# A change to a kernel

A Trainium2 kernel in raw Bass. Each change is traced through the code before it is run; then its result is given, and at the end why.

## The inputs

The reference program's inputs, by name, type and shape:

~~~text
dense_ctx: float32 [2048, 16]
ids: int32 [2048, 40]
tbl_0: float32 [1000, 32]
tbl_1: float32 [12500, 32]
tbl_2: float32 [1250, 32]
tbl_3: float32 [1250, 32]
tbl_4: float32 [12500, 32]
tbl_5: float32 [125000, 32]
tbl_6: float32 [125000, 32]
tbl_7: float32 [125000, 32]
tbl_8: float32 [12500, 32]
tbl_9: float32 [1250, 32]
tbl_10: float32 [1000, 32]
tbl_11: float32 [12500, 32]
tbl_12: float32 [12500, 32]
tbl_13: float32 [12500, 32]
tbl_14: float32 [125000, 32]
tbl_15: float32 [125000, 32]
tbl_16: float32 [1250, 32]
tbl_17: float32 [125000, 32]
tbl_18: float32 [12500, 32]
tbl_19: float32 [12500, 32]
tbl_20: float32 [12500, 32]
tbl_21: float32 [12500, 32]
tbl_22: float32 [1250, 32]
tbl_23: float32 [1250, 32]
tbl_24: float32 [1000, 32]
tbl_25: float32 [12500, 32]
tbl_26: float32 [12500, 32]
tbl_27: float32 [1250, 32]
tbl_28: float32 [1250, 32]
tbl_29: float32 [12500, 32]
tbl_30: float32 [1000, 32]
tbl_31: float32 [12500, 32]
tbl_32: float32 [12500, 32]
tbl_33: float32 [12500, 32]
tbl_34: float32 [1000, 32]
tbl_35: float32 [12500, 32]
tbl_36: float32 [1250, 32]
tbl_37: float32 [1250, 32]
tbl_38: float32 [1000, 32]
tbl_39: float32 [1000, 32]
W_top1: float32 [796, 512]
b_top1: float32 [512]
W_top2: float32 [512, 256]
b_top2: float32 [256]
W_top3: float32 [256, 1]
L0_rec_bilinear_matrices: float32 [780, 32, 32]
~~~

## The kernel

This version passes the check below. Lines that stand in the diff are not repeated here, as marked.

~~~python
import numpy as np
import concourse.bass as bass
import concourse.mybir as mybir
from contextlib import ExitStack
F32 = mybir.dt.float32
F16 = mybir.dt.float16
BF16 = mybir.dt.bfloat16
I32 = mybir.dt.int32
ALU = mybir.AluOpType
ACT = mybir.ActivationFunctionType
P = 128
FIELDS, DIM = 40, 32
BATCH, DENSE = 2048, 16
H1, H2 = 512, 256
CF = P // DIM
CHUNKS = FIELDS // CF
PAIRS = FIELDS * (FIELDS - 1) // 2
ROWS = [256, 512, 512, 512, 256]
OFF = [sum(ROWS[:o]) for o in range(len(ROWS))]
BLOCKS = len(ROWS)
NB = max(ROWS)
SUBS = NB // P
assert sum(ROWS) == BATCH
CHUNK_OF_STEP = [CHUNKS - 1 - c for c in range(CHUNKS)]
UNITS = [(a, J) for a in CHUNK_OF_STEP for J in range(CHUNKS - 1, a - 1, -1)]
NU = len(UNITS)
FIRST_UNIT = [UNITS.index((a, CHUNKS - 1)) for a in CHUNK_OF_STEP]
UPT = 8
ZT = (NU + UPT - 1) // UPT
DENSE_SLOT = UPT - 1
assert NU % UPT == UPT - 1 and DENSE == CF * CF
def slot_runs():
    runs = []
    for t in range(ZT):
        ks = range(t * UPT, min(NU, (t + 1) * UPT))
        for a in CHUNK_OF_STEP:
            js = [UNITS[k][1] for k in ks if UNITS[k][0] == a]
            if js:
                first = min(k for k in ks if UNITS[k][0] == a) - t * UPT
                runs.append((t, a, min(js), max(js), first))
    return runs
RUNS = slot_runs()
SLOT = {(a, J): slot + J - lo for _, a, lo, hi, slot in RUNS for J in range(lo, hi + 1)}
def rows_of(k):
    a, J = UNITS[k]
    return range(CF - 1) if a == J else range(CF)
def half_rows(ks, h):
    return [r for r in range(2 * h, 2 * h + 2) if any(r in rows_of(k) for k in ks)]
CYCLES, FIRST_CYCLE = [], []
for _o in range(BLOCKS):
    _k = 0
    FIRST_CYCLE.append(len(CYCLES))
    while _k < NU:
        _ks = [_k]
        while (len(_ks) * ROWS[_o] < NB and _ks[-1] + 1 < NU and (_ks[-1] + 1) % UPT
               and UNITS[_ks[-1] + 1][0] == UNITS[_k][0]):
            _ks.append(_ks[-1] + 1)
        CYCLES.append((_o, _ks))
        _k += len(_ks)
G = len(CYCLES)
FIRST_CYCLE.append(G)
CYCLE_OF = {(o, k): g for g, (o, ks) in enumerate(CYCLES) for k in ks}
def pair(i, j):
    return i * (FIELDS - 1) - i * (i - 1) // 2 + (j - i - 1)
W_WIDTH = [P * (CHUNKS - a) for a in CHUNK_OF_STEP]
W_START = [sum(W_WIDTH[:c]) for c in range(CHUNKS)]
W_COLS = sum(W_WIDTH)
W1_LOADS = []
for _t, _a, _lo, _hi, _slot in RUNS:
    for _i in range(CF * _a, CF * _a + CF):
        _j = max(CF * _lo, _i + 1)
        if _j < CF * _hi + CF:
            W1_LOADS.append((_t, DIM * (_i - CF * _a) + CF * _slot + _j - CF * _lo, pair(_i, _j), CF * _hi + CF - _j))
for _r in range(CF):
# ... lines 75 to 98 stand in the diff
        _cycles = max(1, _share * _n // (NU - 2)) if _job else _share * _n // (NU - 2)
        if _job:
            place(_job, _parts, FIRST_CYCLE[_o] + _at, _cycles)
        _at += _cycles
    assert _at <= _n
for _j in range(RESULTS):
    JOBS.append(("mlp", BLOCKS - 1, _j))
JOB = {job: n for n, job in enumerate(JOBS)}
# ... lines 107 to 131 stand in the diff
            return ctx.enter_context(nc.sbuf_tensor(name, shape, dt))
        def ps(name, shape):
            return ctx.enter_context(nc.psum_tensor(name, shape, F32))
        def sem(name):
            return ctx.enter_context(nc.semaphore(name))
        NL = len(LOOKED)
# ... lines 138 to 144 stand in the diff
        ones = sb("ones", [KP, ONES, CF, NB], BF16)
        rows = sb("rows", [P, R_SLOTS, SUBS, CF, DIM])
# ... lines 147 to 155 stand in the diff
        W3 = sb("W3", [P, H2 // P])
        b1 = sb("b1", [P, H1 // P])
        b2 = sb("b2", [P, H2 // P])
# ... lines 159 to 164 stand in the diff
        idx_rows = nc.dram_tensor("idx_rows", (NL, BATCH), F16).ap()
        U = ps("U", [P, 2 * U_SLOTS, NB])
        bank_z = ps("bank_z", [P, NB])
        misc = ps("misc", [P, NB])
        ids_loaded = sem("ids_loaded")
        W_zeroed, stage_zeroed, W1_zeroed = sem("W_zeroed"), sem("stage_zeroed"), sem("W1_zeroed")
# ... lines 171 to 181 stand in the diff
        turned, turn_kept = sem("turned"), sem("turn_kept")
        W_landed = [sem(f"W_landed{c}") for c in range(CHUNKS)]
        mlp_loaded = sem("mlp_loaded")
        U_made, multiplied, summed = sem("U_made"), sem("multiplied"), sem("summed")
        z_kept = sem("z_kept")
        mlp_full, misc_kept = sem("mlp_full"), sem("misc_kept")
        y_stored = sem("y_stored")
# ... lines 189 to 196 stand in the diff
        @block.sync
        def _(sp):
            sp.dma_start(idx[:], ids.rearrange("(t p) f -> p t f", p=P)).then_inc(ids_loaded, 16)
            def load_W(c):
                for r in range(CF):
                    i = CF * CHUNK_OF_STEP[c] + r
                    if i < FIELDS - 1:
                        sp.dma_start(W[r * DIM:(r + 1) * DIM, W_START[c] + (r + 1) * DIM:W_START[c] + W_WIDTH[c]
                                       ].rearrange("d (j e) -> d j e", e=DIM),
# ... lines 206 to 220 stand in the diff
                for t in range(ROWS[o] // P):
                    sp.dma_start(dense[:, t, :, CF * DENSE_SLOT:],
                                 dense_ctx[OFF[o] + t * P:OFF[o] + t * P + P, :].rearrange("p (r s) -> p r s", s=CF)
                                 ).then_inc(dense_loaded, 16)
            def store_y(o):
                sp.wait_ge(misc_kept, JOB[("mlp", o, RESULTS - 1)] + 1)
# ... lines 227 to 248 stand in the diff
            sp.dma_start(W2[:], W_top2.rearrange("(m p) n -> p m n", p=P)).then_inc(mlp_loaded, 16)
            with nc.allow_non_contiguous_dma(reason="biases and output column, a few values"):
# ... lines 251 to 265 stand in the diff
        def _(pool):
            nc.gpsimd.memset(ident[:], 0.0).then_inc(ident_made, 1)
            nc.gpsimd.iota(row_of_i[:], pattern=[[1, KC]], base=0, channel_multiplier=KC).then_inc(row_of_made, 1)
            pool.wait_ge(ident_made, 1)
            nc.gpsimd.affine_select(out=ident[:], in_=ident[:], compare_op=ALU.not_equal, fill=1.0, base=0,
                                    pattern=[[-1, P]], channel_multiplier=1).then_inc(ident_made, 1)
            pool.wait_ge(ids_loaded, 16)
# ... lines 273 to 279 stand in the diff
                            out=rows[:, n % R_SLOTS, t, f, :], out_offset=None, in_=tables[field][:, :],
                            in_offset=bass.IndirectOffsetOnAxis(
                                ap=idx[:, OFF[o] // P + t, field:field + 1], axis=0),
# ... lines 283 to 294 stand in the diff
                if at >= Z_SLOTS:
                    before = (at - Z_SLOTS) // ZT
                    act.wait_ge(mlp_full, before * RESULTS + H1 // P)
                nc.scalar.activation(z[:, at % Z_SLOTS, 0:ROWS[o]], bank_z[:, 0:ROWS[o]], ACT.Copy
                                     ).then_inc(z_kept, 1)
            def keep_turn(o, c):
                n, N = TURN[(o, c)], ROWS[o]
                at = 2 * (U_USE[("turn", o, c)] % U_SLOTS)
# ... lines 303 to 322 stand in the diff
                act.wait_ge(mlp_full, o * RESULTS + j + 1)
                if j < H1 // P:
                    done = nc.scalar.activation(h1[:, j, 0:N], bank[:, 0:N], ACT.Relu, bias=b1[:, j:j + 1])
                elif j < RESULTS - 1:
                    m = j - H1 // P
                    done = nc.scalar.activation(h2[:, m, 0:N], bank[:, 0:N], ACT.Relu, bias=b2[:, m:m + 1])
                else:
                    if o:
                        act.wait_ge(y_stored, o * 16)
# ... lines 332 to 342 stand in the diff
                    if ks[-1] % UPT == UPT - 1 or ks[-1] == NU - 1:
# ... lines 344 to 349 stand in the diff
                            keep_look(o, j)
                        else:
                            keep_mlp(o, j, misc)
                for o, c in TURN_AT[g]:
                    keep_turn(o, c)
            for j in range(RESULTS):
# ... lines 356 to 394 stand in the diff
                N, R = ROWS[o], len(half_rows(ks, h))
                at = 2 * (U_USE[("half", g, h)] % U_SLOTS)
                if 2 * g + h >= P_SLOTS:
                    dve.wait_ge(summed, (2 * g + h - P_SLOTS) // 2 + 1)
                dve.wait_ge(U_made, 2 * g + h + 1)
                slots = [x_slot(o, UNITS[k][1]) for k in ks]
                m = 0
                while m < len(ks):
                    n = 1
                    while m + n < len(ks) and slots[m + n] == slots[m] + n:
                        n += 1
                    last = nc.vector.tensor_tensor(
                        prod[:, (2 * g + h) % P_SLOTS, 0:R, m * N:(m + n) * N].rearrange("p r (m n) -> p r m n", m=n),
                        U[:, at:at + R, m * N:(m + n) * N].rearrange("p r (m n) -> p r m n", m=n),
# ... lines 409 to 442 stand in the diff
                last.then_inc(ones_used, 1)
            def wait_U(user):
                n = U_USE[user]
                if n >= U_SLOTS:
                    prior = U_USERS[n - U_SLOTS]
                    if prior[0] == "half":
                        pe.wait_ge(multiplied, 2 * prior[1] + prior[2] + 1)
                    else:
                        pe.wait_ge(turn_kept, TURN[prior[1:]] + 1)
                return 2 * (n % U_SLOTS)
            def turn(o, c):
                n = TURN[(o, c)]
# ... lines 455 to 461 stand in the diff
                last.then_inc(turned, 1)
            def project(g):
                o, ks = CYCLES[g]
# ... lines 465 to 474 stand in the diff
                second = wait_U(("half", g, 1))
                for h, at in enumerate((first, second)):
                    for m, k in enumerate(ks):
                        at_W = W_START[c] + (UNITS[k][1] - a) * P
                        for r in half_rows(ks, h):
                            last = nc.tensor.matmul(U[:, at + r % 2, m * N:(m + 1) * N],
                                                    W[r * DIM:(r + 1) * DIM, at_W:at_W + P],
                                                    x_T[r * DIM:(r + 1) * DIM, x_slot(o, a), 0:N],
                                                    start=True, stop=True, skip_group_check=True)
                    last.then_inc(U_made, 1)
# ... lines 485 to 491 stand in the diff
                    slot = SLOT[UNITS[k]]
                    sel = select[:, CF * (UPT - 1 - slot):CF * (UPT - 1 - slot) + DIM]
                    for r in rows_of(k):
                        users = [q for q in range(t * UPT, min(NU, t * UPT + UPT)) if r in rows_of(q)]
                        last = nc.tensor.matmul(bank_z[r * DIM:(r + 1) * DIM, 0:N], sel,
                                                prod[:, (2 * g + r // 2) % P_SLOTS, r % 2, m * N:(m + 1) * N],
                                                start=(k == users[0]), stop=(k == users[-1] and t < ZT - 1),
                                                skip_group_check=True)
                if ks[-1] == NU - 1:
                    pe.wait_ge(dense_loaded, 16 * sum(ROWS[:o + 1]) // P)
                    for h in range(N // P):
                        for r in range(CF):
                            last = nc.tensor.matmul(bank_z[r * DIM:(r + 1) * DIM, h * P:(h + 1) * P],
                                                    dense[:, h, r, :], ident[:], start=False, stop=True,
                                                    skip_group_check=True)
                last.then_inc(summed, 1)
            def mlp(o, j, t, bank):
                N, depth = ROWS[o], MLP_DEPTH[j]
                if o == 0 and j == 0 and t == 0:
                    pe.wait_ge(mlp_loaded, 16 * MLP_LOADS)
                if j == 0:
                    pe.wait_ge(z_kept, o * ZT + t + 1)
                for q in range(CF if j < RESULTS - 1 else 1):
                    if j < H1 // P:
                        lhs = W1[:, t, j * P + q * DIM:j * P + (q + 1) * DIM]
                        rhs = z[:, (o * ZT + t) % Z_SLOTS, 0:N]
                    elif j < RESULTS - 1:
                        m = j - H1 // P
                        lhs = W2[:, t, m * P + q * DIM:m * P + (q + 1) * DIM]
                        rhs = h1[:, t, 0:N]
                    else:
                        lhs, rhs = W3[:, t:t + 1], h2[:, t, 0:N]
                    res = bank[q * DIM:(q + 1) * DIM, 0:N] if j < RESULTS - 1 else bank[0:1, 0:N]
                    last = nc.tensor.matmul(res, lhs, rhs, start=(t == 0), stop=(t == depth - 1),
                                            skip_group_check=True)
                if t == depth - 1:
# ... lines 528 to 539 stand in the diff
                    project(g + 1)
                if g >= 1:
                    sum_up(g - 1)
                for kind, o, j, i in MISC_AT[g]:
                    if kind == "look":
                        look(o, j, i)
                    else:
                        if i == 0:
                            pe.wait_ge(misc_kept, JOB[(kind, o, j)])
                        mlp(o, j, i, misc)
                for o, c in TURN_AT[g]:
                    turn(o, c)
            sum_up(G - 1)
            o, n = BLOCKS - 1, JOB[("mlp", BLOCKS - 1, 0)]
            pe.wait_ge(misc_kept, n)
            for t in range(ZT):
                for j in range(H1 // P):
                    mlp(o, j, t, misc if j == 0 else U[:, j - 1, :])
            for t in range(H1 // P):
                pe.wait_ge(misc_kept, n + t + 1)
                for j in (4, 5):
                    mlp(o, j, t, U[:, j - 1, :])
            for t in range(H2 // P):
                pe.wait_ge(misc_kept, n + 4 + t + 1)
                mlp(o, 6, t, U[:, 5, :])
def kernel(**inputs):
    import concourse.bacc as bacc
    from concourse.bass_utils import run_bass_kernel_spmd
    nc = bacc.Bacc("TRN2", target_bir_lowering=False, num_devices=1)
    arrays, args = {}, {}
    for name, value in inputs.items():
        a = np.ascontiguousarray(value)
        arrays["in_" + name] = a
        args[name] = nc.dram_tensor("in_" + name, a.shape, mybir.dt.from_np(a.dtype), kind="ExternalInput").ap()
    out = nc.dram_tensor("out_y", (BATCH, 1), F32, kind="ExternalOutput").ap()
    dlrm_tower(nc, args["dense_ctx"], args["ids"], [args[f"tbl_{f}"] for f in range(FIELDS)], args["W_top1"],
               args["b_top1"], args["W_top2"], args["b_top2"], args["W_top3"], args["L0_rec_bilinear_matrices"], out)
    r = run_bass_kernel_spmd(nc, [arrays], core_ids=[0])
    return r.results[0]["out_y"]
~~~

## The check

Each version is built for the chip and then run in the instruction-level simulator with its race detector on. The run must end, and the outputs must be finite and agree with the reference within bounds. A version can fail by a data race, a semaphore race, a deadlock, NaN or inf, wrong values, a read of memory that it has not written, or a refusal by the build. The simulator fills memory that was never written with NaN and refuses most reads of bytes that still belong to an earlier tile.

## Change 1, to the kernel above

~~~diff
--- before.py
+++ after.py
@@ -75,24 +75,49 @@
     W1_LOADS.append((ZT - 1, DIM * _r + CF * DENSE_SLOT, PAIRS + CF * _r, CF))
 MLP_LOADS = len(W1_LOADS) + 4
 KC, KP = 10, 125
-LOOKED = [36, 37, 38, 39, 0, 2, 3]
-GROUPS = [(9, [36, 37, 38, 39]), (0, [0, 2, 3])]
-VOCAB = {36: 1250, 37: 1250, 38: 1000, 39: 1000, 0: 1000, 2: 1250, 3: 1250}
-GATHERED = [[f for f in range(CF) if CF * a + f not in LOOKED] for a in CHUNK_OF_STEP]
-GROUP_OF_STEP = {CHUNK_OF_STEP.index(a): q for q, (a, _) in enumerate(GROUPS)}
+GROUPS = [[36, 37, 38, 39], [0, 9, 2, 3], [28, 30, 34, 27], [16, 24, 22, 23]]
+LOOKED = [f for fs in GROUPS for f in fs]
+VOCAB = {0: 1000, 24: 1000, 30: 1000, 34: 1000, 38: 1000, 39: 1000, 2: 1250, 3: 1250, 9: 1250, 16: 1250,
+         22: 1250, 23: 1250, 27: 1250, 28: 1250, 36: 1250, 37: 1250}
+LOOKS = [[2, 3, 1]] + [[0, 2, 3, 1] if o <= 1 else [0, 1] for o in range(1, BLOCKS)]
+LOOKED_IN = [[f for q in LOOKS[o] for f in GROUPS[q]] for o in range(BLOCKS)]
+GATHERED = [[[f for f in range(CF) if CF * a + f not in LOOKED_IN[o]] for a in CHUNK_OF_STEP] for o in range(BLOCKS)]
+REACH = [4, 1, 2, 1]
+def runs(places):
+    found = []
+    for p in places:
+        if found and p == found[-1][1] + 1 and p - found[-1][0] < REACH[found[-1][0]]:
+            found[-1][1] = p
+        else:
+            found.append([p, p])
+    return found
+def looked_runs(q):
+    found = []
+    for s, field in enumerate(GROUPS[q]):
+        J, f = divmod(field, CF)
+        if (found and found[-1][0] == J and found[-1][1] + found[-1][3] == f
+                and found[-1][3] < min(REACH[found[-1][1]], REACH[found[-1][2]])):
+            found[-1][3] += 1
+        else:
+            found.append([J, f, s, 1])
+    return found
 MLP_DEPTH = [ZT] * (H1 // P) + [H1 // P] * (H2 // P) + [H2 // P]
 RESULTS = len(MLP_DEPTH)
-JOBS = [("look", 0, 0)]
+JOBS = [("look", 0, q) for q in LOOKS[0][:2]]
 MISC_AT = {g: [] for g in range(-1, G)}
 def place(job, parts, first, cycles):
     JOBS.append(job)
     for i in range(parts):
         MISC_AT[first + i * cycles // parts].append(job + (i,))
 def shares(o):
-    found = [(("mlp", o - 1, j), ZT, 7) for j in range(H1 // P)] if o else [(None, 0, 28)]
-    found.append((("look", o, 1), KC, 8))
-    found += [(("mlp", o - 1, j), MLP_DEPTH[j], w) for j, w in ((4, 4), (5, 4), (6, 1))] if o else [(None, 0, 9)]
-    return found + ([(("look", o + 1, 0), KC, 8)] if o + 1 < BLOCKS else [])
+    wide = o + 1 < BLOCKS and 2 in LOOKS[o + 1]
+    if o:
+        found = [(("mlp", o - 1, j), ZT, 5 if wide else 6) for j in range(H1 // P)]
+        found[2:2] = [(("look", o, 1), KC, 7 if wide else 6)]
+        found += [(("mlp", o - 1, j), MLP_DEPTH[j], w) for j, w in ((4, 3), (5, 3), (6, 1))]
+    else:
+        found = [(None, 0, 10), (("look", o, 1), KC, 9), (None, 0, 5)]
+    return found + ([(("look", o + 1, q), KC, 6 if wide else 8) for q in LOOKS[o + 1][:-1]] if o + 1 < BLOCKS else [])
 for _o in range(BLOCKS):
     _at, _n = 0, FIRST_CYCLE[_o + 1] - FIRST_CYCLE[_o] - 1
     for _job, _parts, _share in shares(_o):
@@ -107,25 +132,25 @@
 JOB_PARTS = {job: KC if job[0] == "look" else MLP_DEPTH[job[2]] for job in JOBS}
 LOOK_ORDER = [job[1:] for job in JOBS if job[0] == "look"]
 LOOK_PART = {(o, q, k): n * KC + k for n, (o, q) in enumerate(LOOK_ORDER) for k in range(KC)}
-TURN_AT = {g: [] for g in range(-1, G)}
+TURN_AT = {g: [] for g in range(-2, G)}
 for _o in range(BLOCKS):
     for _c in range(CHUNKS):
-        if GATHERED[_c]:
-            TURN_AT[max(-1, CYCLE_OF[(_o, FIRST_UNIT[_c])] - (3 if _o else 2))].append((_o, _c))
-TURNS = [t for g in range(-1, G) for t in TURN_AT[g]]
+        if GATHERED[_o][_c]:
+            TURN_AT[max(-2, CYCLE_OF[(_o, FIRST_UNIT[_c])] - (3 if _o else 2))].append((_o, _c))
+TURNS = [t for g in range(-2, G) for t in TURN_AT[g]]
 TURN = {t: n for n, t in enumerate(TURNS)}
 U_SLOTS = 3
-U_USERS = []
+U_USERS = [("turn",) + t for t in TURN_AT[-2]]
 for _g in range(-1, G):
     if _g + 1 < G:
         U_USERS += [("half", _g + 1, 0), ("half", _g + 1, 1)]
     U_USERS += [("turn",) + t for t in TURN_AT[_g]]
 U_USE = {user: n for n, user in enumerate(U_USERS)}
-X_SLOTS, R_SLOTS, P_SLOTS, Z_SLOTS, ONES = 13, 12, 6, 10, 4
+X_SLOTS, R_SLOTS, P_SLOTS, Z_SLOTS, ONES = 13, 6, 6, 10, 4
 def x_slot(o, J):
     return (o * CHUNKS + CHUNK_OF_STEP.index(J)) % X_SLOTS
 def turned_with(slot, n):
-    return sum((ROWS[o] // P) * len(GATHERED[c]) for o, c in TURNS[:n + 1] if TURN[(o, c)] % R_SLOTS == slot)
+    return sum((ROWS[o] // P) * len(GATHERED[o][c]) for o, c in TURNS[:n + 1] if TURN[(o, c)] % R_SLOTS == slot)
 def dlrm_tower(nc, dense_ctx, ids, tables, W_top1, b_top1, W_top2, b_top2, W_top3, bil, out):
     with ExitStack() as ctx:
         def sb(name, shape, dt=F32):
@@ -138,7 +163,7 @@
         idx = sb("idx", [P, BATCH // P, FIELDS], I32)
         idx_f = sb("idx_f", [P, BATCH // P, NL])
         idx_T = sb("idx_T", [NL, BATCH], F16)
-        idx_wide = [sb(f"idx_wide{q}", [KP, len(fs), NB], F16) for q, (_, fs) in enumerate(GROUPS)]
+        idx_wide = sb("idx_wide", [KP, 2, CF, NB], F16)
         row_of = sb("row_of", [P, KC])
         row_of_i = sb("row_of_i", [P, KC], I32)
         tabs = sb("tabs", [P, NL, 3, KC * DIM], BF16)
@@ -147,9 +172,6 @@
         x_T = sb("x_T", [P, X_SLOTS, NB])
         W = sb("W", [P, W_COLS])
         prod = sb("prod", [P, P_SLOTS, 2, NB])
-        stage = prod[:].rearrange("p s r n -> p (s r n)")[:, 0:NL * KC * DIM].rearrange("p (f n) -> p f n", f=NL)
-        rest = prod[:].rearrange("p s r n -> p (s r n)")[:, NL * KC * DIM:2 * NL * KC * DIM].rearrange(
-            "p (f n) -> p f n", f=NL)
         z = sb("z", [P, Z_SLOTS, NB])
         W1 = sb("W1", [P, ZT, H1])
         W2 = sb("W2", [P, H1 // P, H2])
@@ -159,6 +181,10 @@
         h1 = sb("h1", [P, H1 // P, NB])
         h2 = sb("h2", [P, H2 // P, NB])
         y = sb("y", [1, NB])
+        whole = [z[:, ZT:], h1[:], prod[:, 0:P_SLOTS // 2], prod[:, P_SLOTS // 2:]]
+        flat = [whole[0].rearrange("p s n -> p (s n)"), whole[1].rearrange("p s n -> p (s n)"),
+                whole[2].rearrange("p s r n -> p (s r n)"), whole[3].rearrange("p s r n -> p (s r n)")]
+        stage = [part[:, 0:CF * KC * DIM].rearrange("p (f n) -> p f n", f=CF) for part in flat]
         dense = sb("dense", [P, SUBS, CF, DIM])
         ident = sb("ident", [P, P])
         select = sb("select", [P, 2 * DIM - CF])
@@ -171,11 +197,10 @@
         dense_zeroed, select_zeroed, constants = sem("dense_zeroed"), sem("select_zeroed"), sem("constants")
         ident_made, row_of_made = sem("ident_made"), sem("row_of_made")
         tabs_landed = [sem(f"tabs_landed{q}") for q in range(len(GROUPS))]
-        hi_split, rest_made, mid_split, mid_rest_made, low_split = (
-            sem("hi_split"), sem("rest_made"), sem("mid_split"), sem("mid_rest_made"), sem("low_split"))
+        hi_split, rest_made, mid_split, low_split = sem("hi_split"), sem("rest_made"), sem("mid_split"), sem("low_split")
         idx_f_made, idx_T_full, idx_T_made = sem("idx_f_made"), sem("idx_T_full"), sem("idx_T_made")
-        idx_stored = sem("idx_stored")
-        wide_landed = [sem(f"wide_landed{q}") for q in range(len(GROUPS))]
+        first_stored, idx_stored = sem("first_stored"), sem("idx_stored")
+        wide_landed = [sem(f"wide_landed{s}") for s in range(2)]
         row_of_f_made = sem("row_of_f_made")
         ones_made, ones_used = sem("ones_made"), sem("ones_used")
         gathered = [sem(f"gathered{s}") for s in range(R_SLOTS)]
@@ -189,8 +214,10 @@
         dense_loaded = sem("dense_loaded")
         block = ctx.enter_context(nc.Block())
         def group_cols(q):
-            at = LOOKED.index(GROUPS[q][1][0])
-            return slice(at, at + len(GROUPS[q][1]))
+            return slice(CF * q, CF * q + CF)
+        split_order = LOOKS[0] + [0]
+        def look_bank(o, q):
+            return bank_z if (o, q) == (0, LOOKS[0][1]) else misc
         def last_use(n):
             o, c = divmod(n, CHUNKS)
             return 2 * (CYCLE_OF[(o, UNITS.index((0, CHUNK_OF_STEP[c])))] + 1)
@@ -206,15 +233,18 @@
                                      bil[pair(i, i + 1):pair(i, FIELDS - 1) + 1].rearrange("j d e -> d j e")
                                      ).then_inc(W_landed[c], 16)
             def load_tabs(q):
-                for f in GROUPS[q][1]:
-                    sp.dma_start(stage[0:VOCAB[f] // KC, LOOKED.index(f), :],
+                for s, f in enumerate(GROUPS[q]):
+                    sp.dma_start(stage[q][0:VOCAB[f] // KC, s, :],
                                  tables[f].rearrange("(p k) d -> p (k d)", k=KC)).then_inc(tabs_landed[q], 16)
-            def load_wide(o, q):
-                if o:
-                    sp.wait_ge(ones_made, (LOOK_ORDER.index((o - 1, q)) + 1) * KC)
-                sp.dma_start(idx_wide[q][:, :, 0:ROWS[o]],
+            def load_wide(n):
+                o, q = LOOK_ORDER[n]
+                if n >= 2:
+                    sp.wait_ge(ones_made, (n - 1) * KC)
+                if o == 1:
+                    sp.wait_ge(idx_stored, 16)
+                sp.dma_start(idx_wide[:, n % 2, :, 0:ROWS[o]],
                              idx_rows[group_cols(q), OFF[o]:OFF[o] + ROWS[o]].partition_broadcast(KP)
-                             ).then_inc(wide_landed[q], 16)
+                             ).then_inc(wide_landed[n % 2], 16)
             def load_dense(o):
                 if o:
                     sp.wait_ge(summed, FIRST_CYCLE[o])
@@ -227,22 +257,31 @@
                 sp.dma_start(out[OFF[o]:OFF[o] + ROWS[o], :].rearrange("n o -> o n"), y[0:1, 0:ROWS[o]]
                              ).then_inc(y_stored, 16)
             sp.wait_ge(stage_zeroed, 1)
-            load_tabs(0)
+            load_tabs(2)
+            load_tabs(3)
             sp.wait_ge(W_zeroed, 1)
             load_W(0)
+            sp.wait_ge(idx_T_made, 1)
+            sp.dma_start(idx_rows[:, 0:ROWS[0]], idx_T[:, 0:ROWS[0]]).then_inc(first_stored, 16)
             load_W(1)
-            sp.wait_ge(idx_T_made, 1)
-            sp.dma_start(idx_rows[:, :], idx_T[:]).then_inc(idx_stored, 16)
+            sp.wait_ge(first_stored, 16)
+            load_wide(0)
+            load_wide(1)
             load_W(2)
-            sp.wait_ge(idx_stored, 16)
-            load_wide(0, 0)
-            load_wide(0, 1)
             load_W(3)
+            sp.wait_ge(idx_T_made, 2)
+            sp.dma_start(idx_rows[:, ROWS[0]:], idx_T[:, ROWS[0]:]).then_inc(idx_stored, 16)
+            load_W(4)
+            load_wide(2)
+            load_wide(3)
+            sp.wait_ge(stage_zeroed, 2)
             load_tabs(1)
+            load_W(5)
+            load_tabs(0)
+            for c in range(6, CHUNKS):
+                load_W(c)
             sp.wait_ge(dense_zeroed, 1)
             load_dense(0)
-            for c in range(4, CHUNKS):
-                load_W(c)
             sp.wait_ge(W1_zeroed, 1)
             for t, row, at, n in W1_LOADS:
                 sp.dma_start(W1[row:row + n, t, :], W_top1[at:at + n, :]).then_inc(mlp_loaded, 16)
@@ -251,15 +290,16 @@
                 sp.dma_start(W3[:], W_top3.rearrange("(m p) o -> p (m o)", p=P)).then_inc(mlp_loaded, 16)
                 sp.dma_start(b1[:], b_top1.rearrange("(m p) -> p m", p=P)).then_inc(mlp_loaded, 16)
                 sp.dma_start(b2[:], b_top2.rearrange("(m p) -> p m", p=P)).then_inc(mlp_loaded, 16)
-            load_wide(1, 0)
-            load_wide(1, 1)
+            for n in range(4, LOOK_ORDER.index((1, 1)) + 1):
+                load_wide(n)
             for o in range(1, BLOCKS):
-                if o + 1 < BLOCKS:
-                    load_wide(o + 1, 0)
                 load_dense(o)
-                if o + 1 < BLOCKS:
-                    load_wide(o + 1, 1)
+                loads = [n for n, (b, _) in enumerate(LOOK_ORDER) if b == o + 1]
+                for n in loads[:2]:
+                    load_wide(n)
                 store_y(o - 1)
+                for n in loads[2:]:
+                    load_wide(n)
             store_y(BLOCKS - 1)
             sp.wait_ge(y_stored, 16 * BLOCKS)
         @block.gpsimd
@@ -273,7 +313,7 @@
             for n, (o, c) in enumerate(TURNS):
                 if n >= R_SLOTS:
                     pool.wait_ge(turned, n - R_SLOTS + 1)
-                for f in GATHERED[c]:
+                for f in GATHERED[o][c]:
                     field = CF * CHUNK_OF_STEP[c] + f
                     for t in range(ROWS[o] // P):
                         nc.gpsimd.indirect_dma_start(
@@ -283,12 +323,12 @@
                         ).then_inc(gathered[n % R_SLOTS], 16)
         @block.scalar
         def _(act):
-            def split_tabs(q):
-                cols = group_cols(q)
-                act.wait_ge(tabs_landed[q], 16 * len(GROUPS[q][1]))
-                nc.scalar.activation(tabs[:, cols, 0, :], stage[:, cols, :], ACT.Copy).then_inc(hi_split, 1)
-                act.wait_ge(rest_made, q + 1)
-                nc.scalar.activation(tabs[:, cols, 1, :], rest[:, cols, :], ACT.Copy).then_inc(mid_split, 1)
+            def split_hi(q):
+                act.wait_ge(tabs_landed[q], 16 * CF)
+                nc.scalar.activation(tabs[0:KP, group_cols(q), 0, :], stage[q][0:KP], ACT.Copy).then_inc(hi_split, 1)
+            def split_mid(q):
+                act.wait_ge(rest_made, split_order.index(q) + 1)
+                nc.scalar.activation(tabs[0:KP, group_cols(q), 1, :], stage[q][0:KP], ACT.Copy).then_inc(mid_split, 1)
             def keep_z(o, t):
                 act.wait_ge(summed, CYCLE_OF[(o, min(NU, t * UPT + UPT) - 1)] + 1)
                 at = o * ZT + t
@@ -303,20 +343,20 @@
                 if o * CHUNKS + c >= X_SLOTS:
                     act.wait_ge(multiplied, last_use(o * CHUNKS + c - X_SLOTS))
                 act.wait_ge(turned, n + 1)
-                lo, hi = DIM * GATHERED[c][0], DIM * GATHERED[c][-1] + DIM
-                nc.scalar.activation(x_T[lo:hi, x_slot(o, CHUNK_OF_STEP[c]), 0:N], U[lo:hi, at, 0:N], ACT.Copy
-                                     ).then_inc(turn_kept, 1)
+                for first, end in runs(GATHERED[o][c]):
+                    lo, hi = DIM * first, DIM * end + DIM
+                    last = nc.scalar.activation(x_T[lo:hi, x_slot(o, CHUNK_OF_STEP[c]), 0:N], U[lo:hi, at, 0:N],
+                                                ACT.Copy)
+                last.then_inc(turn_kept, 1)
             def keep_look(o, q):
-                N, (J, fs) = ROWS[o], GROUPS[q]
-                n = o * CHUNKS + CHUNK_OF_STEP.index(J)
-                if n >= X_SLOTS:
-                    act.wait_ge(multiplied, last_use(n - X_SLOTS))
+                N, bank = ROWS[o], look_bank(o, q)
                 act.wait_ge(ones_used, LOOK_PART[(o, q, KC - 1)] + 1)
-                if q == 1:
-                    nc.scalar.activation(x_T[0:DIM, x_slot(o, J), 0:N], misc[0:DIM, 0:N], ACT.Copy)
-                    last = nc.scalar.activation(x_T[2 * DIM:, x_slot(o, J), 0:N], misc[2 * DIM:, 0:N], ACT.Copy)
-                else:
-                    last = nc.scalar.activation(x_T[:, x_slot(o, J), 0:N], misc[:, 0:N], ACT.Copy)
+                for J, f, s, count in looked_runs(q):
+                    n = o * CHUNKS + CHUNK_OF_STEP.index(J)
+                    if n >= X_SLOTS:
+                        act.wait_ge(multiplied, last_use(n - X_SLOTS))
+                    last = nc.scalar.activation(x_T[f * DIM:(f + count) * DIM, x_slot(o, J), 0:N],
+                                                bank[s * DIM:(s + count) * DIM, 0:N], ACT.Copy)
                 last.then_inc(misc_kept, 1)
             def keep_mlp(o, j, bank):
                 N = ROWS[o]
@@ -332,11 +372,19 @@
                     done = nc.scalar.activation(y[0:1, 0:N], bank[0:1, 0:N], ACT.Copy)
                 done.then_inc(misc_kept, 1)
             act.wait_ge(idx_T_full, 1)
-            nc.scalar.activation(idx_T[:], U[0:NL, 0:BATCH // NB, :].rearrange("p b n -> p (b n)"), ACT.Copy
-                                 ).then_inc(idx_T_made, 1)
-            split_tabs(0)
-            keep_look(0, 0)
-            split_tabs(1)
+            nc.scalar.activation(idx_T[:, 0:ROWS[0]], misc[0:NL, 0:ROWS[0]], ACT.Copy).then_inc(idx_T_made, 1)
+            for q in LOOKS[0][:2]:
+                split_hi(q)
+            for q in LOOKS[0][:2]:
+                split_mid(q)
+            act.wait_ge(idx_T_full, 2)
+            nc.scalar.activation(idx_T[:, ROWS[0]:], U[0:NL, 2:, :].rearrange("p b n -> p (b n)")[:, 0:BATCH - ROWS[0]],
+                                 ACT.Copy).then_inc(idx_T_made, 1)
+            for o, c in TURN_AT[-2]:
+                keep_turn(o, c)
+            for q in LOOKS[0][:2]:
+                keep_look(0, q)
+            split_at = {1: (split_hi, 1), 4: (split_mid, 1), 6: (split_hi, 0), 9: (split_mid, 0)}
             for g in range(-1, G + 1):
                 if g >= 1:
                     o, ks = CYCLES[g - 1]
@@ -344,6 +392,9 @@
                         keep_z(o, ks[-1] // UPT)
                 if g == G:
                     break
+                if g in split_at:
+                    split, q = split_at[g]
+                    split(q)
                 for kind, o, j, i in MISC_AT[g]:
                     if i == JOB_PARTS[(kind, o, j)] - 1:
                         if kind == "look":
@@ -356,39 +407,48 @@
                 keep_mlp(BLOCKS - 1, j, misc if j == 0 else U[:, j - 1, :])
         @block.vector
         def _(dve):
-            nc.vector.memset(stage[:], 0.0).then_inc(stage_zeroed, 1)
+            for q in LOOKS[0][:2]:
+                for s, f in enumerate(GROUPS[q]):
+                    if VOCAB[f] < KC * KP:
+                        zero = nc.vector.memset(stage[q][3 * DIM:, s, :], 0.0)
+            zero.then_inc(stage_zeroed, 1)
             for c in range(CHUNKS):
                 zero = nc.vector.memset(W[:, W_START[c]:W_START[c] + P], 0.0)
             zero.then_inc(W_zeroed, 1)
             dve.wait_ge(ids_loaded, 16)
-            nc.vector.tensor_copy(idx_f[:, :, 0:4], idx[:, :, 36:40])
-            nc.vector.tensor_copy(idx_f[:, :, 4:5], idx[:, :, 0:1])
-            nc.vector.tensor_copy(idx_f[:, :, 5:7], idx[:, :, 2:4]).then_inc(idx_f_made, 1)
+            nc.vector.tensor_copy(idx_f[:, :, 8:10], idx[:, :, 28:31:2])
+            nc.vector.tensor_copy(idx_f[:, :, 10:11], idx[:, :, 34:35])
+            nc.vector.tensor_copy(idx_f[:, :, 11:12], idx[:, :, 27:28])
+            nc.vector.tensor_copy(idx_f[:, :, 12:14], idx[:, :, 16:25:8])
+            nc.vector.tensor_copy(idx_f[:, :, 14:16], idx[:, :, 22:24])
+            nc.vector.tensor_copy(idx_f[:, :, 4:6], idx[:, :, 0:10:9])
+            nc.vector.tensor_copy(idx_f[:, :, 6:8], idx[:, :, 2:4])
+            nc.vector.tensor_copy(idx_f[:, :, 0:4], idx[:, :, 36:40]).then_inc(idx_f_made, 1)
             dve.wait_ge(row_of_made, 1)
             nc.vector.tensor_copy(row_of[:], row_of_i[:]).then_inc(row_of_f_made, 1)
+            nc.vector.memset(select[:], 0.0).then_inc(select_zeroed, 1)
             nc.vector.memset(dense[:], 0.0).then_inc(dense_zeroed, 1)
-            nc.vector.memset(select[:], 0.0).then_inc(select_zeroed, 1)
             dve.wait_ge(select_zeroed, 1)
             for s in range(CF):
                 at = CF * (UPT - 1) + s
                 last = nc.vector.memset(select[s * DIM:(s + 1) * DIM, at:at + 1], 1.0)
             last.then_inc(constants, 1)
-            def split_tabs(q):
-                cols = group_cols(q)
-                dve.wait_ge(hi_split, q + 1)
-                nc.vector.tensor_tensor(rest[:, cols, :], stage[:, cols, :], tabs[:, cols, 0, :], ALU.subtract
+            nc.vector.memset(W1[:], 0.0).then_inc(W1_zeroed, 1)
+            def split_rest(q):
+                dve.wait_ge(hi_split, split_order.index(q) + 1)
+                nc.vector.tensor_tensor(stage[q][0:KP], stage[q][0:KP], tabs[0:KP, group_cols(q), 0, :], ALU.subtract
                                         ).then_inc(rest_made, 1)
-                dve.wait_ge(mid_split, q + 1)
-                nc.vector.tensor_tensor(tabs[:, cols, 2, :], rest[:, cols, :], tabs[:, cols, 1, :], ALU.subtract
-                                        ).then_inc(low_split, 1)
+            def split_low(q):
+                dve.wait_ge(mid_split, split_order.index(q) + 1)
+                nc.vector.tensor_tensor(tabs[0:KP, group_cols(q), 2, :], stage[q][0:KP],
+                                        tabs[0:KP, group_cols(q), 1, :], ALU.subtract).then_inc(low_split, 1)
             def one_hot(o, q, k):
-                N, fs = ROWS[o], GROUPS[q][1]
-                n = LOOK_PART[(o, q, k)]
+                N, n, w = ROWS[o], LOOK_PART[(o, q, k)], LOOK_ORDER.index((o, q))
                 if k == 0:
-                    dve.wait_ge(wide_landed[q], 16 * (o + 1))
+                    dve.wait_ge(wide_landed[w % 2], 16 * (w // 2 + 1))
                 if n >= ONES:
                     dve.wait_ge(ones_used, n - ONES + 1)
-                nc.vector.tensor_scalar(ones[:, n % ONES, 0:len(fs), 0:N], idx_wide[q][:, :, 0:N],
+                nc.vector.tensor_scalar(ones[:, n % ONES, :, 0:N], idx_wide[:, w % 2, :, 0:N],
                                         row_of[0:KP, k:k + 1], None, ALU.is_equal).then_inc(ones_made, 1)
             def multiply(g, h):
                 o, ks = CYCLES[g]
@@ -409,34 +469,46 @@
                         x_T[:, slots[m]:slots[m] + n, 0:N].unsqueeze(1).to_broadcast([P, R, n, N]), ALU.mult)
                     m += n
                 last.then_inc(multiplied, 1)
-            split_tabs(0)
+            for q in (1, 0):
+                for s, f in enumerate(GROUPS[q]):
+                    if VOCAB[f] < KC * KP:
+                        zero = nc.vector.memset(stage[q][3 * DIM:, s, :], 0.0)
+            zero.then_inc(stage_zeroed, 1)
+            for q in LOOKS[0][:2]:
+                split_rest(q)
+            for q in LOOKS[0][:2]:
+                split_low(q)
             dve.wait_ge(row_of_f_made, 1)
-            for k in range(KC):
-                one_hot(0, 0, k)
-            nc.vector.memset(W1[:], 0.0).then_inc(W1_zeroed, 1)
-            split_tabs(1)
-            dve.wait_ge(low_split, len(GROUPS))
+            for q in LOOKS[0][:2]:
+                for k in range(KC):
+                    one_hot(0, q, k)
+            dve.wait_ge(low_split, 2)
+            split_at = {2: (split_rest, 1), 5: (split_low, 1), 7: (split_rest, 0), 10: (split_low, 0)}
             for g in range(G):
                 multiply(g, 0)
                 multiply(g, 1)
+                if g in split_at:
+                    split, q = split_at[g]
+                    split(q)
                 for kind, o, q, k in MISC_AT.get(g + 1, []):
                     if kind == "look":
                         one_hot(o, q, k)
         @block.tensor
         def _(pe):
             def look(o, q, k):
-                N, (J, fs) = ROWS[o], GROUPS[q]
+                N, bank = ROWS[o], look_bank(o, q)
                 n, job = LOOK_PART[(o, q, k)], JOB[("look", o, q)]
-                if k == 0 and job:
+                if k == 0 and job >= 2:
                     pe.wait_ge(misc_kept, job)
                 if o == 0 and k == 0:
-                    pe.wait_ge(low_split, q + 1)
+                    pe.wait_ge(low_split, split_order.index(q) + 1)
+                if o == 1 and k == 0 and q == 0:
+                    pe.wait_ge(low_split, len(split_order))
                 pe.wait_ge(ones_made, n + 1)
                 for part in range(3):
-                    for s, field in enumerate(fs):
-                        f = field - CF * J
-                        last = nc.tensor.matmul(misc[f * DIM:(f + 1) * DIM, 0:N],
-                                                tabs[0:KP, LOOKED.index(field), part, k * DIM:(k + 1) * DIM],
+                    for s in range(CF):
+                        last = nc.tensor.matmul(bank[s * DIM:(s + 1) * DIM, 0:N],
+                                                tabs[0:KP, CF * q + s, part, k * DIM:(k + 1) * DIM],
                                                 ones[:, n % ONES, s, 0:N],
                                                 start=(k == 0 and part == 0), stop=(k == KC - 1 and part == 2),
                                                 skip_group_check=True)
@@ -455,7 +527,7 @@
                 at = wait_U(("turn", o, c))
                 pe.wait_ge(gathered[n % R_SLOTS], 16 * turned_with(n % R_SLOTS, n))
                 for t in range(ROWS[o] // P):
-                    for f in GATHERED[c]:
+                    for f in GATHERED[o][c]:
                         last = nc.tensor.matmul(U[f * DIM:(f + 1) * DIM, at, t * P:(t + 1) * P],
                                                 rows[:, n % R_SLOTS, t, f, :], ident[:], start=True, stop=True,
                                                 skip_group_check=True)
@@ -465,10 +537,11 @@
                 N, a = ROWS[o], UNITS[ks[0]][0]
                 c = CHUNK_OF_STEP.index(a)
                 if ks[0] == FIRST_UNIT[c]:
-                    if GATHERED[c]:
+                    if GATHERED[o][c]:
                         pe.wait_ge(turn_kept, TURN[(o, c)] + 1)
-                    if c in GROUP_OF_STEP:
-                        pe.wait_ge(misc_kept, JOB[("look", o, GROUP_OF_STEP[c])] + 1)
+                    for q in LOOKS[o]:
+                        if any(f // CF == a for f in GROUPS[q]):
+                            pe.wait_ge(misc_kept, JOB[("look", o, q)] + 1)
                     if o == 0:
                         pe.wait_ge(W_landed[c], 16 * (CF if c else CF - 1))
                 first = wait_U(("half", g, 0))
@@ -485,7 +558,9 @@
             def sum_up(g):
                 o, ks = CYCLES[g]
                 N, t = ROWS[o], ks[0] // UPT
-                if ks[0] % UPT == 0 and g:
+                if g == 0:
+                    pe.wait_ge(misc_kept, JOB[("look", 0, LOOKS[0][1])] + 1)
+                elif ks[0] % UPT == 0:
                     pe.wait_ge(z_kept, o * ZT + t)
                 pe.wait_ge(multiplied, 2 * g + 2)
                 for m, k in enumerate(ks):
@@ -528,12 +603,22 @@
                     last.then_inc(mlp_full, 1)
             pe.wait_ge(ident_made, 2)
             pe.wait_ge(idx_f_made, 1)
-            for t in range(BATCH // P):
-                last = nc.tensor.matmul(U[0:NL, t // SUBS, t % SUBS * P:(t % SUBS + 1) * P], idx_f[:, t, :], ident[:],
+            first = ROWS[0] // P
+            for t in range(first):
+                last = nc.tensor.matmul(misc[0:NL, t * P:(t + 1) * P], idx_f[:, t, :], ident[:], start=True, stop=True,
+                                        skip_group_check=True)
+            last.then_inc(idx_T_full, 1)
+            for t in range(first, BATCH // P):
+                at, row = (t - first) % SUBS, 2 + (t - first) // SUBS
+                last = nc.tensor.matmul(U[0:NL, row, at * P:(at + 1) * P], idx_f[:, t, :], ident[:],
                                         start=True, stop=True, skip_group_check=True)
             last.then_inc(idx_T_full, 1)
-            for k in range(KC):
-                look(0, 0, k)
+            for o, c in TURN_AT[-2]:
+                turn(o, c)
+            for q in LOOKS[0][:2]:
+                for k in range(KC):
+                    look(0, q, k)
+            pe.wait_ge(idx_T_made, 2)
             pe.wait_ge(constants, 1)
             for g in range(-1, G):
                 if g + 1 < G:
~~~

### Trace

1. The diff, in order.
 - Job tables: GROUPS becomes four groups of four fields; LOOKS is new and per-block, GATHERED becomes per-block, and shares() changes its lists; JOBS starts with two looks; `runs`, `looked_runs` and REACH cut the copies.
 - TURN_AT gains index -2; R_SLOTS goes from 12 to 6; `idx_wide` becomes a ring of two.
 - `stage` moves onto z slots 7 to 9, h1 and the two halves of prod; `rest` is dropped.
 - Semaphores: mid_rest_made goes, first_stored comes, wide_landed is per ring slot.
 - sync queue: the index store is split in two, load order changes.
 - scalar: split_hi and split_mid, keep_turn by runs, keep_look over several chunks.
 - vector: zeroing, idx_f copies, in-place residues, split_at.
 - tensor: look_bank (misc or bank_z), project waits per group, sum_up(0) wait, split transposes, an early turn.

2. Do the stage views fit and are they free? A stage takes 4*10*32 = 1280 floats; z[:, 7:] has 3*512 = 1536, h1 2048, half of prod 3072. keep_z of block 0 writes z slots 0 to 6 only. multiply writes prod after `dve.wait_ge(low_split, 2)`, and that count follows mid_split and so ScalarE's last read. h1 is first written by an mlp result in block 1. Closed.

3. Are all idx_f columns filled in LOOKED order? 8:10 takes 28 and 30, 10 takes 34, 11 takes 27, 12:14 takes 16 and 24, 14:16 takes 22 and 23, 4:6 takes 0 and 9, 6:8 takes 2 and 3, 0:4 takes 36 to 39. All sixteen match. Ids up to 1249 are exact in F16.

4. Which banks do the early parts use? Transposes for the first 256 rows write misc; the other 14 tiles write U rows 2 to 5. The turn at -2 is use 0, rows 0 and 1. look(0,2) overwrites misc after low_split 1, which follows mid_split and, on ScalarE, the idx_T copy before it. look(0,3) uses bank_z, and sum_up(0) waits for misc_kept 2. `pe.wait_ge(idx_T_made, 2)` stands before project(0). Closed.

5. Ring of idx_wide: LOOK_ORDER is (0,2),(0,3),(0,1),(1,0),(1,2),(1,3),(1,1),(2,0),... load_wide(2) waits for ones_made 10, load_wide(3) for 20 and idx_stored 16; the reader waits for 16*(w//2+1) on its own slot's semaphore. Each overwrite follows its last one_hot. Closed.

6. Split copies: keep_look takes 32-partition pieces except group 0 (128 from 0) and the pairs starting at 64. runs([1,2,3]) gives [1] and [2,3]. The Trainium skill gives no limit on length by start partition; the cuts stay within their 32-partition blocks or start at 0 or 64.

7. Does split_at hang? ScalarE does hi(1) at g=1 and mid(1) at 4; VectorE does rest(1) after multiply(2) and low(1) after multiply(5). look(0,1,0) on TensorE needs low_split 3; multiply(5) needs project(5), issued an iteration earlier, and summed 3. No cycle there.

8. Where do the block-1 looks land? Block 0 has ROWS 256, so a cycle takes two units of one chunk and one UPT tile. Cycles per chunk from a=9 down to 0: 1, 1, 2, 2, 3, 4, 4, 4, 5, 6, in all 32, so _n = 31. shares(0), with wide true: None 10 gives 310//53 = 5; look(0,1) gives 279//53 = 5 (cycles 5 to 9); None 5 gives 2, so _at = 12. Each look(1,q) gets 186//53 = 3: (1,0) at 12 to 14, (1,2) at 15 to 17, (1,3) at 18 to 20. JOB numbers: (1,0) 3, (1,2) 4, (1,3) 5.

9. Can keep_look(1,2) run at ScalarE's g=17? Its runs for GROUPS[2] = [28, 30, 34, 27] are J=7, J=7, J=8, J=6. The code:
`n = o * CHUNKS + CHUNK_OF_STEP.index(J)` and `if n >= X_SLOTS: act.wait_ge(multiplied, last_use(n - X_SLOTS))`.
J=7 gives n=12 and J=8 gives n=11, both under 13. J=6 is step 3, n=13, so it waits for last_use(0). That is chunk 9 of block 0: UNITS.index((0, 9)) = 45, the first unit of a=0, whose cycle is 1+1+2+2+3+4+4+4+5 = 26. The wait is for multiplied ≥ 2*27 = 54.

10. Can `multiplied` reach 54 while ScalarE stands there? misc_kept has been raised by jobs 0 to 3, so it is 4; the job-4 increment comes after the blocked copy. TensorE at iteration 18 issues project(19), sum_up(17), then look(1,3,0), whose `pe.wait_ge(misc_kept, job)` asks for 5. It stops. VectorE can multiply at most through cycle 19, so multiplied is at most 40. project(26) lies in iteration 25, behind that wait.

11. Might another queue free it? Only VectorE's multiply raises `multiplied`, and it waits on U_made from TensorE. Even without look(1,3), project(21) (a=1, all four fields gathered) needs turn_kept for the turn at 21-2 = 19, which ScalarE issues after g=17. The Trainium skill states that the ScalarE queue is strict FIFO, so nothing passes the wait. The cycle is ScalarE on multiplied 54, VectorE on U_made, TensorE on misc_kept 5.

12. Was this wait reachable in the earlier version? There only look(o+1, 0) ran a block ahead, with J=9 and n=10, which needs no wait. The chunk-6 field in a look placed a whole block early is new.

13. R_SLOTS 6: pool waits for turned n-5 before reuse, and turned_with counts each slot's gathers. This adds no fault before the stop.

14. Forecast: everything up to about cycle 17 is ordered; then the cycle in steps 9 to 11 holds on every schedule. A hang is expected before any output is stored.

Verdict before the run: it deadlocks (chance of passing: 3 in 100).

### Result

The version deadlocked.

~~~text
DeadlockException: Deadlock detected!
simulate(): machine quiescent with 11 timeline(s) still parked — deadlock:
  Core 0: ACT waits for DVE, DVE waits for PE, PE waits for ACT.
  Core 0: ACT is stuck at I-1782 (Activation, kernel.py:358): multiplied (Sem147) is 38 and must be >= 54. DVE I-2389 (TensorTensor, kernel.py:466) would add 1, but comes 4 instructions after I-2382, where DVE is stuck; 419 more instructions would add to it.
  Core 0: DVE is stuck at I-2382 (TensorScalarPtr, kernel.py:451): ones_used (Sem126) is 50 and must be >= 51. PE I-4881 (Matmult, kernel.py:510) would add 1, but comes 12 instructions after I-4869, where PE is stuck; 79 more instructions would add to it.
  Core 0: PE is stuck at I-4869 (EventSemaphore, just before kernel.py:510): misc_kept (Sem151) is 4 and must be >= 5. ACT I-1782 (Activation, kernel.py:358) would add 1, but ACT is stuck at it; 43 more instructions would add to it.
  Core 0: PL is stuck at I-543 (RegisterMove, just before kernel.py:319): turned (Sem133) is 8 and must be >=
~~~

## Trying a fix

Steps 9 to 11 found it: ACT needs `multiplied` 54 against 38, PE needs `misc_kept` 5 against 4. The same slip sits in (1,3), whose n = 13, 14, 15 need up to 56. Both looks must end after cycle 26; the second `None` share places all three later.

~~~diff
--- before.py
+++ after.py
@@ -117,5 +117,5 @@
         found += [(("mlp", o - 1, j), MLP_DEPTH[j], w) for j, w in ((4, 3), (5, 3), (6, 1))]
     else:
-        found = [(None, 0, 10), (("look", o, 1), KC, 9), (None, 0, 5)]
+        found = [(None, 0, 10), (("look", o, 1), KC, 9), (None, 0, 21)]
     return found + ([(("look", o + 1, q), KC, 6 if wide else 8) for q in LOOKS[o + 1][:-1]] if o + 1 < BLOCKS else [])
 for _o in range(BLOCKS):
~~~

Share 21 gives 651//53 = 12 cycles, so the looks run at 22 to 24, 25 to 27 and 28 to 30, ending at `_at` 31, exactly `_n`. At 27 and 30 the waits for 54 and 56 need only multiplies of cycles 26 and 27, whose projections precede any blocked wait. Both looks precede projects 33 and 38. No space or job order changes; a later fault in blocks 1 to 4, never reached so far, is the remaining risk. Chance of passing: 84 in 100.

The patched version passed the check.

The pass confirms that the later placement removes the circular wait; it was not run on a chip. The patch cures the fault. It also delays look (1,0), whose n=10 needs no wait, giving up its earlier start, and leaves no spare slot: `_at` equals `_n`. "Both looks must end after cycle 26" is false: (1,2) could end at 25 with no look at cycle 26. `place` has no assert on slot release.

## Why change 1 failed

A wait needs a producer that is not queued behind it, directly or through the waits of other engines. This rule comes from the code and the message. A chip would hang too, since the Trainium skill makes the ScalarE and VectorE queues strict FIFO and lets TensorE reorder only weight loads. Before the change, the one look placed a block ahead filled chunk 9, whose ring slot had its last use in an earlier block or no earlier user.

The trace in hindsight. The forecast was right. Steps 8 to 10 decided it: placement at cycles 15 to 17, n=13, the wait for 54 and the stop at misc_kept 5 all recount. Step 11 is false in "VectorE on U_made": VectorE stopped at a one_hot on ones_used. Step 10's bound of 40 holds; the run stopped at 38, because one_hot n=54 stands before multiply(19). Step 12's "with J=9 and n=10, which needs no wait" holds only for block 1; for blocks 2 to 4, n is 20, 30 and 40, and the copy waits on last_use(7), (17) and (27), in earlier blocks.

To carry over. When a job that fills a ring slot is placed earlier, or made to fill another slot, compute the cycle whose work frees that slot and check that the in-order queues can issue that cycle before they need the job's own result.
